# A change to a kernel

A Trainium2 kernel in raw Bass. Each change is traced through the code before it is run; then its result is given, and at the end why.

## The inputs

From the reference program:

~~~python
kernel_name = 'mk_seq_preln_d1_jaxref_r4_9e2440'
~~~

The reference program's inputs, by name, type and shape:

~~~text
L0_attn_x: float32 [2, 1024, 512]
L0_attn_wq: float32 [512, 512]
L0_attn_wk: float32 [512, 128]
L0_attn_wv: float32 [512, 128]
L0_attn_wo: float32 [512, 512]
L0_ffn_gate_W_packed: int32 [4096, 256]
L0_ffn_gate_scales: float32 [4096, 16]
L0_ffn_up_W_packed: int32 [4096, 256]
L0_ffn_up_scales: float32 [4096, 16]
L0_ffn_down_W_packed: int32 [512, 2048]
L0_ffn_down_scales: float32 [512, 128]
~~~

## The kernel

This version passes the check below. Parts that the changes do not touch are left out, as marked.

~~~python
from contextlib import ExitStack
import concourse.bass as bass
import numpy as np
from concourse import mybir
F32 = mybir.dt.float32
F32R = mybir.dt.float32r
BF16 = mybir.dt.bfloat16
FP8 = mybir.dt.float8e5
I32 = mybir.dt.int32
U32 = mybir.dt.uint32
ALU = mybir.AluOpType
ACT = mybir.ActivationFunctionType
AX_X = mybir.AxisListType.X
P = 128
B, T, D = 2, 1024, 512
HEADS, KV_HEADS, HD = 16, 4, 32
REP = HEADS // KV_HEADS
KV = KV_HEADS * HD
MLP, QBLOCK = 4096, 32
TILES = B * T // P
QT_TILES = T // P
DC = D // P
BANK = 512
EPS = 1e-5
MASKED = -1e30
VW = 2 * HD + 1
GELU_C, GELU_A = 0.7978845608028654, 0.044715
GROUP = 2 * P
GROUPS = MLP // GROUP
CHUNKS = B * T // BANK
WORDS = D // 2 * GROUP // P
CODE_SCALE = float(2 ** 14)
class Slots:
    def __init__(self, count, period, first, lag):
        self.count, self.period, self.first, self.lag = count, period, first, lag
    def run(self, eng, emit):
        loops = (self.count - self.first) // self.period
        for j in range(self.first):
            emit(0, j)
        with eng.Fori(0, loops) as k:
            for j in range(self.first, self.first + self.period):
                emit(k, j)
        for j in range(self.first, self.count + self.lag - loops * self.period):
            emit(loops, j)
    def live(self, k, j):
        return not isinstance(k, int) or 0 <= self.period * k + j < self.count
def wait(eng, sem, value):
    if not isinstance(value, int) or value > 0:
        eng.wait_ge(sem, value)
def block_kernel(nc, x_in, wq_in, wk_in, wv_in, wo_in, rope_in, codes_in, scales_in, out):
    with ExitStack() as ctx:
        def sem(name):
            return ctx.enter_context(nc.semaphore(name))
        def in_scope(scope):
            return lambda name, cols, dt=F32: scope.enter_context(nc.sbuf_tensor(name, [P, cols], dt))
        sb = in_scope(ctx)
        x_res = sb("x_res", TILES * D)
        ident = sb("ident", P)
        ident_bf = sb("ident_bf", P, BF16)
        causal = sb("causal", P, BF16)
# ... lines 61 to 65 left out
        minus_half = sb("minus_half", 1)
        xn = [sb(f"xn{r}", D) for r in range(2)]
        lhs_hi = [sb(f"lhs_hi{r}", D, F32R) for r in range(2)]
        lhs_lo = [sb(f"lhs_lo{r}", D, F32R) for r in range(2)]
        neg_part = [sb(f"neg_part{r}", REP * 2) for r in range(2)]
        neg_max = sb("neg_max", REP)
        max_parts = [sb(f"max_parts{r}", REP * 2, F32R) for r in range(2)]
        inv_sum = [sb(f"inv_sum{r}", REP) for r in range(2)]
        with ExitStack() as scope_c:
            sb = in_scope(scope_c)
            q_nat = sb("q_nat", KV_HEADS * TILES * P)
            wo_hi = sb("wo_hi", DC * D, F32R)
            wo_lo = sb("wo_lo", DC * D, F32R)
            attn = [sb(f"attn{r}", D) for r in range(2)]
            with ExitStack() as scope_ab:
                sb = in_scope(scope_ab)
                v_nat = sb("v_nat", KV_HEADS * TILES * HD)
                k_stack = sb("k_stack", KV_HEADS * TILES * P, F32R)
                with ExitStack() as scope_a:
                    sb = in_scope(scope_a)
                    W = D + 2 * KV
# ... lines 87 to 96 left out
                wo_raw = sb("wo_raw", DC * D)
                k_blocks = sb("k_blocks", T, F32R)
                v_blocks = sb("v_blocks", QT_TILES * VW, F32R)
                probs = [sb(f"probs{r}", BANK) for r in range(4)]
                probs_hi = [sb(f"probs_hi{r}", BANK, F32R) for r in range(4)]
                probs_lo = [sb(f"probs_lo{r}", BANK, F32R) for r in range(4)]
                out_t = [sb(f"out_t{r}", BANK) for r in range(2)]
                part_hi = [sb(f"part_hi{r}", P) for r in range(2)]
                part_lo = [sb(f"part_lo{r}", P) for r in range(2)]
                q_parts = [sb(f"q_parts{r}", REP * 4 * HD, F32R) for r in range(2)]
                q_stack = [sb(f"q_stack{r}", REP * P, F32R) for r in range(4)]
            with ExitStack() as scope_d:
                sb = in_scope(scope_d)
                xt_hi = sb("xt_hi", DC * B * T, F32R)
                xt_lo = sb("xt_lo", DC * B * T, F32R)
                wg_hi, wg_lo = [None, None], [None, None]
                wg_hi[0] = sb("wg_hi0", 6 * WORDS, F32R)
                wg_lo[0] = sb("wg_lo0", 6 * WORDS, F32R)
# ... lines 115 to 119 left out
        sb = in_scope(ctx)
# ... lines 121 to 125 left out
        psum = ctx.enter_context(nc.psum_tensor("psum", [P, 8 * BANK], F32))
        def bank(n, cols=BANK, at=0):
            return psum[:, n * BANK + at:n * BANK + at + cols]
        x_in_dma = [sem("x_in_dma0"), sem("x_in_dma1")]
# ... lines 130 to 137 left out
        b_q_hi, b_q_parts, b_qt_ps, b_qt_sb = sem("b_q_hi"), sem("b_q_parts"), sem("b_qt_ps"), sem("b_qt_sb")
        b_by_query, b_part_max, b_max, b_max_hi, b_max_parts, b_mt_ps, b_mt_sb = (sem("b_" + n) for n in (
            "by_query", "part_max", "max", "max_hi", "max_parts", "mt_ps", "mt_sb"))
        b_by_key, b_exp, b_pv = sem("b_by_key"), sem("b_exp"), sem("b_pv")
# ... lines 142 to 157 left out
        def wait_apart(eng, sem, value):
            wait(eng, sem, value)
            if not isinstance(value, int):
                eng.sem_inc(passed[eng.engine])
        def f32(ap):
            return ap.bitcast(F32)
        def by_g(ap, cols):
            return ap.rearrange("p (g c) -> p g c", g=KV_HEADS, c=cols)
        A = Slots(TILES, period=4, first=6, lag=4)
        def x_tile(t):
            return x_res[:, bass.ds(t * D, D)]
        PAIR_CHUNKS = QT_TILES * (QT_TILES + 1) // 2
        UNITS = KV_HEADS * B * QT_TILES
        BS = Slots(KV_HEADS * B * PAIR_CHUNKS, period=PAIR_CHUNKS, first=10, lag=7)
        FIRST_CHUNK = [i * (i + 1) // 2 for i in range(QT_TILES + 1)]
        def chunk(k, j):
            c = j % PAIR_CHUNKS
            i = max(i for i in range(QT_TILES) if FIRST_CHUNK[i] <= c)
            pair = k + j // PAIR_CHUNKS
            return pair, i, c - FIRST_CHUNK[i], QT_TILES * pair + i, PAIR_CHUNKS * k + j
        def unit_ahead(pair, i, ahead):
            pair, i = pair + (i + ahead) // QT_TILES, (i + ahead) % QT_TILES
            u = QT_TILES * pair + i
            return None if isinstance(u, int) and u >= UNITS else (pair, i, u)
        def n_parts(i):
            return -(-(i + 1) * P // BANK)
        PARTS_BEFORE = [REP * sum(n_parts(a) for a in range(i)) for i in range(QT_TILES + 1)]
        def parts(pair, i):
            at = [(h, c) for h in range(REP) for c in range(n_parts(i))]
            return [(PARTS_BEFORE[-1] * pair + PARTS_BEFORE[i] + n, n % 2, h, c, c * BANK,
                     min((i + 1) * P - c * BANK, BANK)) for n, (h, c) in enumerate(at)]
        def parts_ahead(pair, i, kb):
            if not (unit := unit_ahead(pair, i, 2)):
                return None, []
            p = parts(*unit[:2])
            return unit, p[len(p) * kb // (i + 1):len(p) * (kb + 1) // (i + 1)]
        C = Slots(TILES, period=2, first=6, lag=4)
        GROUP_ITEMS = CHUNKS * 2
        DS = Slots(GROUPS * GROUP_ITEMS, period=2 * GROUP_ITEMS, first=GROUP_ITEMS, lag=2)
        PIECE_AT = {2: 0, 4: 1, 6: 2}
        def piece(k, j):
            if j % GROUP_ITEMS in PIECE_AT and DS.live(k, j + GROUP_ITEMS):
                m = PIECE_AT[j % GROUP_ITEMS]
                g = j // GROUP_ITEMS + 1
                return m, g % 2, 6 * k + 3 * g + m
            return None
        def columns(buf, m):
            return buf[:, m * 2 * WORDS:(m + 1) * 2 * WORDS]
        CONSTS_A = 13
        def half_count(k, j):
            return PAIR_CHUNKS // 2 * k + j // 2 + 1
        block = ctx.enter_context(nc.Block())
        @block.sync
        def _(sp):
# ... lines 212 to 218 left out
            sp.dma_start(wo_raw[:].rearrange("p (c n) -> p c n", c=DC),
                         wo_in.rearrange("(c p) n -> p c n", p=P)).then_inc(wo_dma, 16)
            sp.wait_ge(b_out, KV_HEADS * TILES)
            sp.wait_ge(wo_lo_done, 1)
            def load_group(g):
                sp.dma_start(codes[:], codes_in[bass.ds(g, 1), :, :].rearrange("g p w -> (g p) w")
                             ).then_inc(codes_dma, 16)
                sp.dma_start(scales[:], scales_in[bass.ds(g, 1), :, :].rearrange("g s w -> (g s) w").unsqueeze(1)
                             .broadcast_to([P // 16, 16, 3 * WORDS])).then_inc(scales_dma, 16)
# ... lines 228 to 238 left out
        def _(pool):
            passed[pool.engine] = waits_of_pool
            pool.memset(minus_half[:], -0.5).then_inc(consts, 1)
            pool.memset(ident[:], 0.0).then_inc(consts, 1)
            pool.memset(ident_bf[:], 0.0).then_inc(consts, 1)
            pool.memset(causal[:], 0.0).then_inc(consts, 1)
            pool.memset(causal_t[:], 0.0).then_inc(consts, 1)
            for r in range(2):
                first = by_g(k_parts[r][:], P)[:, :, 0:HD]
                pool.memset(f32(first), 0.0).then_inc(consts, 1)
            pool.wait_ge(consts, 7)
            for r in range(2):
# ... lines 251 to 257 left out
            pool.affine_select(out=causal_t3, in_=causal_t3, compare_op=ALU.is_ge, fill=MASKED, base=0,
                               pattern=[[0, REP], [1, P]], channel_multiplier=-1).then_inc(consts, 1)
            def inverse_deviation(t, r, mean_sem, veps_sem, rstd_sem):
                wait_apart(pool, mean_sem, t + 1)
                pool.tensor_scalar(var_eps[:, r:r + 1], mean_var[:, 2 * r + 1:2 * r + 2], EPS, None,
                                   ALU.add).then_inc(veps_sem, 1)
                pool.wait_ge(veps_sem, t + 1)
                pool.tensor_tensor(rstd[:, r:r + 1], var_eps[:, r:r + 1], minus_half[:],
                                   ALU.pow).then_inc(rstd_sem, 1)
# ... lines 267 to 297 left out
            for r in range(2):
                pool.memset(f32(q_parts[r][:].rearrange("p (h c) -> p h c", h=REP)[:, :, 0:HD]), 0.0).then_inc(consts, 1)
            v_ones = v_blocks[:].rearrange("p (b c) -> p b c", b=QT_TILES)[:, :, VW - 1:VW]
            pool.memset(f32(v_ones), 1.0).then_inc(consts, 1)
            pool.wait_ge(consts, CONSTS_A + 3)
            def query_parts(pair, i, u):
                wait_apart(pool, b_qt_ps, u - 1)
                slots = q_parts[i % 2][:].rearrange("p (h s d) -> p h s d", h=REP, s=4)
                q_in = q_nat[:, bass.ds(u * P, P)].rearrange("p (h d) -> p h d", h=REP)
                pool.tensor_copy(slots[:, :, 1::2, :], q_in.unsqueeze(2).broadcast_to([P, REP, 2, HD])
                                 ).then_inc(b_q_hi, 1)
                wait_apart(pool, b_q_hi, u + 1)
                pool.tensor_tensor(slots[:, :, 2, :], q_in, f32(slots[:, :, 1, :]),
                                   ALU.subtract).then_inc(b_q_parts, 1)
            def pair_block(pair, kb):
                n = QT_TILES * pair + kb
                pool.tensor_copy(k_blocks[:, kb * P:(kb + 1) * P], k_stack[:, bass.ds(pair * T + kb * P, P)]
                                 ).then_inc(b_k_block, 1)
                v_in = v_nat[:, bass.ds(pair * QT_TILES * HD + kb * HD, HD)]
                v_hi = v_blocks[:, kb * VW:kb * VW + HD]
                pool.tensor_copy(v_hi, v_in).then_inc(b_v_hi, 1)
                wait_apart(pool, b_v_hi, n + 1)
                pool.tensor_tensor(v_blocks[:, kb * VW + HD:kb * VW + 2 * HD], v_in, f32(v_hi),
                                   ALU.subtract).then_inc(b_v_block, 1)
            for i in range(2):
                query_parts(0, i, i)
            for kb in range(QT_TILES):
                pair_block(0, kb)
            for i in range(2, 4):
                query_parts(0, i, i)
            def slot_b(k, j):
                if BS.live(k, j):
                    pair, i, kb, u, n = chunk(k, j)
                    if kb == 0 and (unit := unit_ahead(pair, i, 4)):
                        query_parts(*unit)
                if BS.live(k, j - 1) and j % 2 == 1:
                    r = (j - 1) % 4
                    n = PAIR_CHUNKS * k + j - 1
                    pool.wait_ge(b_hi[0], half_count(k, j - 1))
                    pool.tensor_tensor(probs_lo[r][:], probs[r][:], f32(probs_hi[r][:]),
                                       ALU.subtract).then_inc(b_lo[0], 1)
                if BS.live(k, j - 4):
                    pair, i, kb, u, n = chunk(k, j - 4)
                    if i == QT_TILES - 1 and unit_ahead(pair, i, 1):
                        wait_apart(pool, b_pv, n + 1)
                        pair_block(pair + 1, kb)
                if BS.live(k, j - 7):
                    pair, i, kb, u, n = chunk(k, j - 7)
                    if kb == i:
                        wait_apart(pool, b_scaled, u + 1)
                        pool.tensor_tensor(q_nat[:, bass.ds(u * P, P)], part_hi[i % 2][:], part_lo[i % 2][:],
                                           ALU.add).then_inc(b_out, 1)
            BS.run(pool, slot_b)
            pool.wait_ge(b_out, KV_HEADS * TILES)
            def weights_low(m, buf, n):
                pool.wait_ge(d_w_hi, n + 1)
                pool.tensor_tensor(columns(wg_lo[buf], m), w_full[:], f32(columns(wg_hi[buf], m)),
                                   ALU.subtract).then_inc(d_w_lo, 1)
            for m in range(3):
                weights_low(m, 0, m)
            def slot_c(k, j):
                t = 2 * k + j
                if C.live(k, j):
                    wait_apart(pool, c_at_ps, t - 1)
                    pool.tensor_copy(by_g(attn[j % 2][:], P),
                                     q_nat[:].rearrange("p (g c) -> p g c", g=KV_HEADS)[:, :, bass.ds(t * P, P)]
                                     ).then_inc(c_attn, 1)
                if C.live(k, j - 2):
                    inverse_deviation(t - 2, j % 2, c_mean, c_veps, c_rstd)
            C.run(pool, slot_c)
            def slot_d(k, j):
                s = DS.period * k + j
                if p := piece(k, j):
                    weights_low(*p)
                if DS.live(k, j):
                    pool.wait_ge(d_y_hi, s + 1)
                    pool.tensor_tensor(act_lo[j % 4][:], y_buf[j % 2][:], f32(act_hi[j % 4][:]),
                                       ALU.subtract).then_inc(d_y_lo, 1)
            DS.run(pool, slot_d)
        @block.scalar
        def _(act):
            w3 = w_raw[:].rearrange("p (c n) -> p c n", c=DC)
            for src, at, n in ((wq_in, 0, D), (wk_in, D, KV), (wv_in, D + KV, KV)):
                act.dma_start(w3[:, :, at:at + n], src.rearrange("(c p) n -> p c n", p=P)).then_inc(w_dma, 16)
            for b in range(B):
                act.dma_start(rope[:].rearrange("p (b n c) -> p b n c", b=B, n=QT_TILES)[:, b],
                              rope_in.rearrange("(n p) c -> p n c", p=P)).then_inc(rope_dma, 16)
            act.wait_ge(w_dma, 48)
            act.activation(w_hi[:], w_raw[:], ACT.Copy).then_inc(w_hi_done, 1)
            def slot_a(k, j):
                t = A.period * k + j
                if A.live(k, j - 1):
                    r = (j - 1) % 2
                    act.wait_ge(a_xt_ps, t)
                    wait(act, a_qkv_ps, t - 2)
                    act.activation(lhs_hi[r][:], bank(r), ACT.Copy).then_inc(a_xt_hi, 1)
                if A.live(k, j - 4):
                    act.wait_ge(a_kt_ps, t - 3)
                    act.activation(by_g(k_stack[:], B * T)[:, :, bass.ds((t - 4) * P, P)],
                                   by_g(bank(6 + j % 2), P), ACT.Copy).then_inc(a_kt_sb, 1)
                if A.live(k, j - 2):
                    r = j % 2
                    act.wait_ge(a_qkv_ps, t - 1)
                    wait(act, a_rope, t - 3)
                    act.activation(by_g(v_nat[:], TILES * HD)[:, :, bass.ds((t - 2) * HD, HD)],
                                   by_g(bank(3 + 2 * r, KV, KV), HD), ACT.Copy)
                    act.activation(qk_raw[r][:], psum[:, (2 + 2 * r) * BANK:(2 + 2 * r) * BANK + D + KV],
                                   ACT.Copy).then_inc(a_qkv_sb, 1)
            A.run(act, slot_a)
            act.wait_ge(wo_dma, 16)
            act.activation(wo_hi[:], wo_raw[:], ACT.Copy).then_inc(wo_hi_done, 1)
            def queries_out(pair, i, u):
                act.wait_ge(b_qt_ps, u + 1)
                wait(act, b_by_key, PAIR_CHUNKS * (pair - (i < 4)) + FIRST_CHUNK[(i - 4) % 8 + 1])
                act.activation(q_stack[i % 4][:], bank(5), ACT.Copy).then_inc(b_qt_sb, 1)
            def maxima_out(pair, i, u):
                act.wait_ge(b_mt_ps, u + 1)
                act.activation(q_stack[i % 4][0:2, :], psum[0:2, 5 * BANK:6 * BANK], ACT.Copy).then_inc(b_mt_sb, 1)
            for i in range(3):
                queries_out(0, i, i)
            maxima_out(0, 0, 0)
            def slot_b(k, j):
                if BS.live(k, j):
                    pair, i, kb, u, n = chunk(k, j)
                    act.wait_ge(b_by_key, n + 1)
                    wait(act, b_pv, n - 3)
                    act.activation(probs[j % 4][:], bank(2 + j % 2), ACT.Exp).then_inc(b_exp, 1)
                    if kb == 0 and (unit := unit_ahead(pair, i, 1)):
                        maxima_out(*unit)
                    if j % 2 == 0:
                        act.wait_ge(b_exp, n + 1)
                        act.activation(probs_hi[j % 4][:], probs[j % 4][:], ACT.Copy).then_inc(b_hi[0], 1)
                    if kb == i and (unit := unit_ahead(pair, i, 3)):
                        queries_out(*unit)
                if BS.live(k, j - 4):
                    pair, i, kb, u, n = chunk(k, j - 4)
                    if kb == i:
                        act.wait_ge(b_pv, n + 1)
                        wait(act, b_out_ps, u - 1)
                        act.activation(out_t[i % 2][0:VW, :], bank(4 + 3 * (i % 2))[0:VW, :],
                                       ACT.Copy).then_inc(b_out_sb, 1)
            BS.run(act, slot_b)
            def weights_high(m, buf, n):
                act.wait_ge(d_w, n + 1)
                act.activation(columns(wg_hi[buf], m), w_full[:], ACT.Copy).then_inc(d_w_hi, 1)
            for m in range(3):
                weights_high(m, 0, m)
            def slot_c(k, j):
                t = 2 * k + j
                if C.live(k, j - 1):
                    r = (j - 1) % 2
                    act.wait_ge(c_at_ps, t)
                    wait(act, c_proj, t - 2)
                    act.activation(lhs_hi[r][:], bank(r), ACT.Copy).then_inc(c_at_hi, 1)
                if C.live(k, j - 4):
                    act.wait_ge(c_xt_ps, t - 3)
                    act.activation(xt_hi[:].rearrange("p (c t) -> p c t", c=DC)[:, :, bass.ds((t - 4) * P, P)],
                                   bank(4 + j % 2).rearrange("p (c t) -> p c t", c=DC),
                                   ACT.Copy).then_inc(c_xt_hi, 1)
            C.run(act, slot_c)
            def slot_d(k, j):
# ... lines 459 to 466 left out
                if p := piece(k, j):
                    wait(act, d_down, DS.period * k + j // GROUP_ITEMS * GROUP_ITEMS)
                    weights_high(*p)
                if DS.live(k, j):
                    act.wait_ge(d_y, s + 1)
                    wait(act, d_down, s - 3)
                    act.activation(act_hi[j % 4][:], y[:], ACT.Copy).then_inc(d_y_hi, 1)
            DS.run(act, slot_d)
        @block.vector
        def _(dve):
            passed[dve.engine] = waits_of_dve
            def moments(t, r, r4, stats_sem, mean_sem):
                st = stats[:, 6 * r:6 * r + 6]
                dve.bn_stats(st, x_tile(t)).then_inc(stats_sem, 1)
                wait_apart(dve, stats_sem, t + 1)
                dve.bn_aggr(mean_var[:, 2 * r4:2 * r4 + 2], st).then_inc(mean_sem, 1)
            def normalise(t, r, r4, xn_sem):
                dve.tensor_scalar(xn[r][:], x_tile(t), mean_var[:, 2 * r4:2 * r4 + 1], rstd[:, r4:r4 + 1],
                                  ALU.subtract, ALU.mult).then_inc(xn_sem, 1)
            def slot_a(k, j):
# ... lines 487 to 498 left out
                if A.live(k, j - 3):
# ... lines 500 to 502 left out
                    for i, (at, n) in enumerate(((0, HEADS), (D, KV_HEADS))):
                        for which, dst in enumerate((by_cos[r], by_sin[r])):
                            table = rope[:, bass.ds((t - 3) * 4 * HD + (2 * i + which) * HD, HD)]
                            last = dve.tensor_tensor(
                                dst[:, at:at + n * HD].rearrange("p (h d) -> p h d", d=HD),
                                qk_raw[r][:, at:at + n * HD].rearrange("p (h d) -> p h d", d=HD),
                                table.unsqueeze(1).broadcast_to([P, n, HD]), ALU.mult)
                    last.then_inc(a_rope, 1)
                if A.live(k, j - 1):
                    r = (j - 1) % 2
                    dve.wait_ge(a_xt_hi, t)
                    dve.tensor_tensor(lhs_lo[r][:], bank(r), f32(lhs_hi[r][:]), ALU.subtract).then_inc(a_xt_lo, 1)
            A.run(dve, slot_a)
            dve.wait_ge(wo_hi_done, 1)
            dve.tensor_tensor(wo_lo[:], wo_raw[:], f32(wo_hi[:]), ALU.subtract).then_inc(wo_lo_done, 1)
            def part_maxima(pair, i, u, pieces):
                for n, r, h, c, at, keys in pieces:
                    dve.wait_ge(b_by_query, n + 1)
                    dve.tensor_reduce(neg_part[i % 2][:, 2 * h + c:2 * h + c + 1], bank(r, keys), axis=AX_X,
                                      op=ALU.max, negate=True).then_inc(b_part_max, 1)
                if pieces and pieces[-1][2] == REP - 1 and pieces[-1][3] == n_parts(i) - 1:
                    dve.wait_ge(b_part_max, pieces[-1][0] + 1)
                    each = neg_part[i % 2][:].rearrange("p (h c) -> p h c", h=REP)[:, :, 0:n_parts(i)]
                    dve.tensor_reduce(neg_max[:], each, axis=AX_X, op=ALU.min).then_inc(b_max, 1)
                    dve.wait_ge(b_max, u + 1)
                    wait(dve, b_mt_ps, u - 1)
                    both = max_parts[i % 2][:].rearrange("p (h s) -> p h s", h=REP)
                    dve.tensor_copy(both[:, :, 0], neg_max[:]).then_inc(b_max_hi, 1)
                    dve.wait_ge(b_max_hi, u + 1)
                    dve.tensor_tensor(both[:, :, 1], neg_max[:], f32(both[:, :, 0]),
                                      ALU.subtract).then_inc(b_max_parts, 1)
            for i in range(2):
                part_maxima(0, i, i, parts(0, i))
            def slot_b(k, j):
                if BS.live(k, j):
                    pair, i, kb, u, n = chunk(k, j)
                    unit, pieces = parts_ahead(pair, i, kb)
                    if unit:
                        part_maxima(*unit, pieces)
                if BS.live(k, j - 1) and j % 2 == 0:
                    r = (j - 1) % 4
                    dve.wait_ge(b_exp, PAIR_CHUNKS * k + j)
                    dve.tensor_copy(probs_hi[r][:], probs[r][:]).then_inc(b_hi[1], 1)
                    dve.wait_ge(b_hi[1], half_count(k, j - 1))
                    dve.tensor_tensor(probs_lo[r][:], probs[r][:], f32(probs_hi[r][:]),
                                      ALU.subtract).then_inc(b_lo[1], 1)
                if BS.live(k, j - 6):
                    pair, i, kb, u, n = chunk(k, j - 6)
                    if kb == i:
                        out3 = bank(6, REP * VW).rearrange("p (h c) -> p h c", h=REP)
                        inv = inv_sum[i % 2]
                        dve.wait_ge(b_out_ps, u + 1)
                        dve.reciprocal(inv[:], out3[:, :, VW - 1]).then_inc(b_inv, 1)
                        dve.wait_ge(b_inv, u + 1)
                        wait(dve, b_out, u - 1)
                        inv3 = inv[:].unsqueeze(2).broadcast_to([P, REP, HD])
                        for dst, at in ((part_hi, 0), (part_lo, HD)):
                            last = dve.tensor_tensor(dst[i % 2][:].rearrange("p (h d) -> p h d", h=REP),
                                                     out3[:, :, at:at + HD], inv3, ALU.mult)
                        last.then_inc(b_scaled, 1)
            BS.run(dve, slot_b)
            def unpack(m, n, group_count):
# ... lines 565 to 582 left out
                for nibble in range(2):
                    last = dve.scalar_tensor_tensor(w_full[:, nibble * WORDS:(nibble + 1) * WORDS],
                                                    value[:, 2 * nibble, :], CODE_SCALE,
                                                    scales[:, m * WORDS:(m + 1) * WORDS], ALU.mult, ALU.mult)
                last.then_inc(d_w, 1)
            for m in range(3):
                unpack(m, m, 16)
# ... lines 590 to 634 left out
        def _(pe):
            pe.wait_ge(consts, CONSTS_A)
            pe.wait_ge(w_lo_done, 1)
            def split_product(dst, lhs, rhs, first=True, last=True, n=DC):
                for c in range(n):
                    for q, (a, b) in enumerate(((0, 0), (0, 1), (1, 0))):
                        mm = pe.matmul(dst, lhs(a, c), rhs(b, c), start=first and c == 0 and q == 0,
                                       stop=last and c == n - 1 and q == 2)
                return mm
            def slot_a(k, j):
# ... lines 645 to 652 left out
                if A.live(k, j - 2):
# ... lines 654 to 657 left out
                    for dst, at, n in ((bank(2 + 2 * r), 0, D), (bank(3 + 2 * r, 2 * KV), D, 2 * KV)):
                        mm = split_product(
                            dst, lambda a, c: (lhs_hi, lhs_lo)[a][r][:, c * P:(c + 1) * P],
                            lambda b, c: (w_hi, w_lo)[b][:, c * W + at:c * W + at + n])
                    mm.then_inc(a_qkv_ps, 1)
                if A.live(k, j - 4):
                    r = j % 2
                    pe.wait_ge(a_k_parts, t - 3)
                    wait(pe, a_kt_sb, t - 5)
                    for g in range(KV_HEADS):
                        tr = pe.transpose(bank(6 + r, P, g * P), f32(k_parts[r][:, g * P:(g + 1) * P]), ident[:])
                    tr.then_inc(a_kt_ps, 1)
            A.run(pe, slot_a)
            pe.wait_ge(a_kt_sb, TILES)
            def queries(pair, i, u):
                pe.wait_ge(b_q_parts, u + 1)
                wait(pe, b_qt_sb, u)
                wait(pe, b_mt_sb, 0 if isinstance(u, int) and u < 3 else u - 1)
                for h in range(REP):
                    tr = pe.transpose(bank(5, P, h * P), f32(q_parts[i % 2][:, h * P:(h + 1) * P]), ident[:])
                tr.then_inc(b_qt_ps, 1)
            def maxima(pair, i, u):
                pe.wait_ge(b_max_parts, u + 1)
                if isinstance(u, int):
                    pe.wait_ge(b_qt_sb, min(max(u + 2, 3), UNITS))
                else:
                    pe.wait_ge(b_qt_sb, u + 2)
                for h in range(REP):
                    tr = pe.transpose(psum[0:2, 5 * BANK + h * P:5 * BANK + (h + 1) * P],
                                      f32(max_parts[i % 2][:, 2 * h:2 * h + 2]), ident[:])
                tr.then_inc(b_mt_ps, 1)
            def scores_by_query(pair, i, u, pieces):
                for n, r, h, c, at, keys in pieces:
                    if n is pieces[0][0]:
                        pe.wait_ge(b_qt_sb, u + 1)
                    wait(pe, b_part_max, n - 1)
                    diagonal = at + keys == (i + 1) * P
                    mm = pe.matmul(bank(r, keys), q_stack[i % 4][:, h * P:(h + 1) * P],
                                   k_stack[:, bass.ds(pair * T + at, keys)], start=True, stop=not diagonal)
                    if diagonal:
                        mm = pe.matmul(bank(r, P, keys - P), ident_bf[:], causal[:], start=False, stop=True)
                    mm.then_inc(b_by_query, 1)
            for i in range(3):
                queries(0, i, i)
            for i in range(2):
                scores_by_query(0, i, i, parts(0, i))
            maxima(0, 0, 0)
            def slot_b(k, j):
                if BS.live(k, j):
                    pair, i, kb, u, n = chunk(k, j)
                    if kb == 0:
                        pe.wait_ge(b_mt_sb, u + 1)
                    if kb == i:
                        pe.wait_ge(b_k_block, QT_TILES * pair + kb + 1)
                    wait(pe, b_exp, n - 1)
                    mm = pe.matmul(bank(2 + j % 2), k_blocks[:, kb * P:(kb + 1) * P], q_stack[i % 4][:],
                                   start=True, stop=kb != i)
                    if kb == i:
                        mm = pe.matmul(bank(2 + j % 2), ident_bf[:], causal_t[:], start=False, stop=True)
                    mm.then_inc(b_by_key, 1)
                    unit, pieces = parts_ahead(pair, i, kb)
                    if unit:
                        scores_by_query(*unit, pieces)
                if BS.live(k, j - 3):
                    pair, i, kb, u, n = chunk(k, j - 3)
                    if kb == 0:
                        wait(pe, b_out_sb, u - 1)
                    if kb == i:
                        pe.wait_ge(b_v_block, QT_TILES * pair + kb + 1)
                    r = (j - 3) % 4
                    pe.wait_ge(b_lo[r % 2], half_count(k, j - 3))
                    for q, part in enumerate((probs_hi, probs_lo)):
                        mm = pe.matmul(bank(4 + 3 * (i % 2))[0:VW, :], v_blocks[:, kb * VW:(kb + 1) * VW], part[r][:],
                                       start=kb == 0 and q == 0, stop=kb == i and q == 1)
                    mm.then_inc(b_pv, 1)
                if BS.live(k, j):
                    pair, i, kb, u, n = chunk(k, j)
                    if kb == 0 and (unit := unit_ahead(pair, i, 1)):
                        maxima(*unit)
                    if kb == i and (unit := unit_ahead(pair, i, 3)):
                        queries(*unit)
                if BS.live(k, j - 5):
                    pair, i, kb, u, n = chunk(k, j - 5)
                    if kb == i:
                        pe.wait_ge(b_out_sb, u + 1)
                        wait(pe, b_scaled, u)
                        for h in range(REP):
                            tr = pe.transpose(bank(6, VW, h * VW), out_t[i % 2][0:VW, h * P:(h + 1) * P],
                                              ident[0:VW, 0:VW])
                        tr.then_inc(b_out_ps, 1)
            BS.run(pe, slot_b)
            pe.wait_ge(wo_lo_done, 1)
            pe.wait_ge(b_out, KV_HEADS * TILES)
            def slot_c(k, j):
                t = 2 * k + j
# ... lines 753 to 759 left out
                if C.live(k, j - 2):
# ... lines 761 to 764 left out
                    mm = split_product(bank(2 + r), lambda a, c: (lhs_hi, lhs_lo)[a][r][:, c * P:(c + 1) * P],
                                       lambda b, c: (wo_hi, wo_lo)[b][:, c * D:(c + 1) * D])
                    mm.then_inc(c_proj, 1)
                if C.live(k, j - 4):
                    r = j % 2
# ... lines 770 to 778 left out
            def slot_d(k, j):
                s = DS.period * k + j
                if DS.live(k, j):
                    g, chunk, half = j // GROUP_ITEMS, j // 2 % CHUNKS, j % 2
                    wait(pe, d_y, s - 1)
                    for m, done in ((0, d_gate), (1, d_up)):
                        if j % GROUP_ITEMS == 0:
                            pe.wait_ge(d_w_lo, 6 * k + 3 * g + m + 1)
                        split_product(
# ... lines 788 to 791 left out
                            lambda b, c: (xt_hi, xt_lo)[b][:, c * B * T + chunk * BANK:
                                                           c * B * T + (chunk + 1) * BANK]).then_inc(done, 1)
                if DS.live(k, j - 2):
                    i = j - 2
# ... lines 796 to 800 left out
                    for n in range(4):
                        if half == 0:
                            wait(pe, d_acc, 4 * (DS.period // 2 * k + i // 2 - 1) + n + 1)
                        mm = split_product(
                            bank(4 + n), lambda a, c: (act_hi, act_lo)[a][i % 4][:, n * P:(n + 1) * P],
                            lambda b, c: columns((wg_hi, wg_lo)[b][g % 2], 2)[:, half * WORDS:(half + 1) * WORDS],
                            first=half == 0, last=half == 1, n=1)
                    mm.then_inc(d_down, 1)
            DS.run(pe, slot_d)
def rope_tables():
    freqs = (1.0 / np.float32(10000.0) ** (np.arange(0, HD, 2, dtype=np.float32) / np.float32(HD))).astype(np.float32)
    angle = np.arange(T, dtype=np.float32)[:, None] * freqs[None, :]
    cos, sin = np.cos(angle), np.sin(angle)
    q = np.concatenate([cos, cos, sin, -sin], axis=1)
    return np.concatenate([q, q / np.float32(np.sqrt(HD))], axis=1).astype(np.float32)
def kernel(**inputs):
# ... lines 817 to 819 left out
    pair, blocks = P, GROUP // QBLOCK
# ... lines 821 to 835 left out
    args = [nc.dram_tensor(f"in_{n}", v.shape, mybir.dt.from_np(v.dtype), kind="ExternalInput").ap()
            for n, v in arrays.items()]
    out = nc.dram_tensor("out", (B * T, D), F32, kind="ExternalOutput").ap()
# ... lines 839 to 842 left out
~~~

## The check

Each version is built for the chip and then run in the instruction-level simulator with its race detector on. The run must end, and the outputs must be finite and agree with the reference within bounds. A version can fail by a data race, a semaphore race, a deadlock, NaN or inf, wrong values, a read of memory that it has not written, or a refusal by the build. The simulator fills memory that was never written with NaN and refuses most reads of bytes that still belong to an earlier tile.

## Change 1, to the kernel above

~~~diff
--- before.py
+++ after.py
@@ -31,11 +31,11 @@
 WORDS = D // 2 * GROUP // P
 CODE_SCALE = float(2 ** 14)
 class Slots:
-    def __init__(self, count, period, first, lag):
-        self.count, self.period, self.first, self.lag = count, period, first, lag
+    def __init__(self, count, period, first, lag, lead=0):
+        self.count, self.period, self.first, self.lag, self.lead = count, period, first, lag, lead
     def run(self, eng, emit):
         loops = (self.count - self.first) // self.period
-        for j in range(self.first):
+        for j in range(-self.lead, self.first):
             emit(0, j)
         with eng.Fori(0, loops) as k:
             for j in range(self.first, self.first + self.period):
@@ -104,7 +104,7 @@
                 part_hi = [sb(f"part_hi{r}", P) for r in range(2)]
                 part_lo = [sb(f"part_lo{r}", P) for r in range(2)]
                 q_parts = [sb(f"q_parts{r}", REP * 4 * HD, F32R) for r in range(2)]
-                q_stack = [sb(f"q_stack{r}", REP * P, F32R) for r in range(4)]
+                q_stack = [sb(f"q_stack{r}", REP * P, F32R) for r in range(QT_TILES)]
             with ExitStack() as scope_d:
                 sb = in_scope(scope_d)
                 xt_hi = sb("xt_hi", DC * B * T, F32R)
@@ -168,29 +168,42 @@
             return x_res[:, bass.ds(t * D, D)]
         PAIR_CHUNKS = QT_TILES * (QT_TILES + 1) // 2
         UNITS = KV_HEADS * B * QT_TILES
-        BS = Slots(KV_HEADS * B * PAIR_CHUNKS, period=PAIR_CHUNKS, first=10, lag=7)
+        BS = Slots(KV_HEADS * B * PAIR_CHUNKS, period=PAIR_CHUNKS, first=10, lag=7, lead=22)
+        LEAD_PARTS, LEAD_QUERIES, LEAD_QUERIES_SB = 20, 17, 16
+        LEAD_BY_QUERY, LEAD_MAXIMA, LEAD_MAXIMA_SB = 14, 4, 3
         FIRST_CHUNK = [i * (i + 1) // 2 for i in range(QT_TILES + 1)]
         def chunk(k, j):
             c = j % PAIR_CHUNKS
             i = max(i for i in range(QT_TILES) if FIRST_CHUNK[i] <= c)
             pair = k + j // PAIR_CHUNKS
             return pair, i, c - FIRST_CHUNK[i], QT_TILES * pair + i, PAIR_CHUNKS * k + j
-        def unit_ahead(pair, i, ahead):
-            pair, i = pair + (i + ahead) // QT_TILES, (i + ahead) % QT_TILES
-            u = QT_TILES * pair + i
-            return None if isinstance(u, int) and u >= UNITS else (pair, i, u)
+        def unit_at(k, j):
+            if not BS.live(k, j):
+                return None
+            pair, i, kb, u, _ = chunk(k, j)
+            return (pair, i, u) if kb == 0 else None
+        def units_before(k, j):
+            if isinstance(k, int):
+                j = min(j, PAIR_CHUNKS * (UNITS // QT_TILES - k))
+                if PAIR_CHUNKS * k + j <= 0:
+                    return 0
+            return chunk(k, j - 1)[3] + 1
         def n_parts(i):
             return -(-(i + 1) * P // BANK)
-        PARTS_BEFORE = [REP * sum(n_parts(a) for a in range(i)) for i in range(QT_TILES + 1)]
-        def parts(pair, i):
-            at = [(h, c) for h in range(REP) for c in range(n_parts(i))]
-            return [(PARTS_BEFORE[-1] * pair + PARTS_BEFORE[i] + n, n % 2, h, c, c * BANK,
-                     min((i + 1) * P - c * BANK, BANK)) for n, (h, c) in enumerate(at)]
-        def parts_ahead(pair, i, kb):
-            if not (unit := unit_ahead(pair, i, 2)):
-                return None, []
-            p = parts(*unit[:2])
-            return unit, p[len(p) * kb // (i + 1):len(p) * (kb + 1) // (i + 1)]
+        def pieces_of(i):
+            out = []
+            for c in range(n_parts(i)):
+                keys = min((i + 1) * P - c * BANK, BANK)
+                heads = min(REP, BANK // keys)
+                out += [(range(h, h + heads), c, c * BANK, keys) for h in range(0, REP, heads)]
+            return out
+        PIECES_BEFORE = [sum(len(pieces_of(a)) for a in range(i)) for i in range(QT_TILES + 1)]
+        def pieces_at(k, j):
+            if not BS.live(k, j):
+                return None, [], False
+            pair, i, kb, u, _ = chunk(k, j)
+            p = [(PIECES_BEFORE[-1] * pair + n, n % 2, *rest) for n, rest in enumerate(pieces_of(i), PIECES_BEFORE[i])]
+            return (pair, i, u), p[len(p) * kb // (i + 1):len(p) * (kb + 1) // (i + 1)], kb == i
         C = Slots(TILES, period=2, first=6, lag=4)
         GROUP_ITEMS = CHUNKS * 2
         DS = Slots(GROUPS * GROUP_ITEMS, period=2 * GROUP_ITEMS, first=GROUP_ITEMS, lag=2)
@@ -319,17 +332,11 @@
                 wait_apart(pool, b_v_hi, n + 1)
                 pool.tensor_tensor(v_blocks[:, kb * VW + HD:kb * VW + 2 * HD], v_in, f32(v_hi),
                                    ALU.subtract).then_inc(b_v_block, 1)
-            for i in range(2):
-                query_parts(0, i, i)
-            for kb in range(QT_TILES):
-                pair_block(0, kb)
-            for i in range(2, 4):
-                query_parts(0, i, i)
             def slot_b(k, j):
-                if BS.live(k, j):
-                    pair, i, kb, u, n = chunk(k, j)
-                    if kb == 0 and (unit := unit_ahead(pair, i, 4)):
-                        query_parts(*unit)
+                if unit := unit_at(k, j + LEAD_PARTS):
+                    query_parts(*unit)
+                if isinstance(k, int) and -QT_TILES <= PAIR_CHUNKS * k + j < 0:
+                    pair_block(0, PAIR_CHUNKS * k + j + QT_TILES)
                 if BS.live(k, j - 1) and j % 2 == 1:
                     r = (j - 1) % 4
                     n = PAIR_CHUNKS * k + j - 1
@@ -338,7 +345,7 @@
                                        ALU.subtract).then_inc(b_lo[0], 1)
                 if BS.live(k, j - 4):
                     pair, i, kb, u, n = chunk(k, j - 4)
-                    if i == QT_TILES - 1 and unit_ahead(pair, i, 1):
+                    if i == QT_TILES - 1 and BS.live(k, j - 4 + PAIR_CHUNKS):
                         wait_apart(pool, b_pv, n + 1)
                         pair_block(pair + 1, kb)
                 if BS.live(k, j - 7):
@@ -408,27 +415,24 @@
             act.activation(wo_hi[:], wo_raw[:], ACT.Copy).then_inc(wo_hi_done, 1)
             def queries_out(pair, i, u):
                 act.wait_ge(b_qt_ps, u + 1)
-                wait(act, b_by_key, PAIR_CHUNKS * (pair - (i < 4)) + FIRST_CHUNK[(i - 4) % 8 + 1])
-                act.activation(q_stack[i % 4][:], bank(5), ACT.Copy).then_inc(b_qt_sb, 1)
+                wait(act, b_by_key, PAIR_CHUNKS * (pair - 1) + FIRST_CHUNK[i + 1])
+                act.activation(q_stack[i][:], bank(5), ACT.Copy).then_inc(b_qt_sb, 1)
             def maxima_out(pair, i, u):
                 act.wait_ge(b_mt_ps, u + 1)
-                act.activation(q_stack[i % 4][0:2, :], psum[0:2, 5 * BANK:6 * BANK], ACT.Copy).then_inc(b_mt_sb, 1)
-            for i in range(3):
-                queries_out(0, i, i)
-            maxima_out(0, 0, 0)
+                act.activation(q_stack[i][0:2, :], psum[0:2, 5 * BANK:6 * BANK], ACT.Copy).then_inc(b_mt_sb, 1)
             def slot_b(k, j):
+                if unit := unit_at(k, j + LEAD_MAXIMA_SB):
+                    maxima_out(*unit)
+                if unit := unit_at(k, j + LEAD_QUERIES_SB):
+                    queries_out(*unit)
                 if BS.live(k, j):
                     pair, i, kb, u, n = chunk(k, j)
                     act.wait_ge(b_by_key, n + 1)
                     wait(act, b_pv, n - 3)
                     act.activation(probs[j % 4][:], bank(2 + j % 2), ACT.Exp).then_inc(b_exp, 1)
-                    if kb == 0 and (unit := unit_ahead(pair, i, 1)):
-                        maxima_out(*unit)
                     if j % 2 == 0:
                         act.wait_ge(b_exp, n + 1)
                         act.activation(probs_hi[j % 4][:], probs[j % 4][:], ACT.Copy).then_inc(b_hi[0], 1)
-                    if kb == i and (unit := unit_ahead(pair, i, 3)):
-                        queries_out(*unit)
                 if BS.live(k, j - 4):
                     pair, i, kb, u, n = chunk(k, j - 4)
                     if kb == i:
@@ -515,13 +519,16 @@
             A.run(dve, slot_a)
             dve.wait_ge(wo_hi_done, 1)
             dve.tensor_tensor(wo_lo[:], wo_raw[:], f32(wo_hi[:]), ALU.subtract).then_inc(wo_lo_done, 1)
-            def part_maxima(pair, i, u, pieces):
-                for n, r, h, c, at, keys in pieces:
+            def row_maxima(unit, its_pieces, last):
+                pair, i, u = unit
+                for n, r, heads, c, at, keys in its_pieces:
                     dve.wait_ge(b_by_query, n + 1)
-                    dve.tensor_reduce(neg_part[i % 2][:, 2 * h + c:2 * h + c + 1], bank(r, keys), axis=AX_X,
-                                      op=ALU.max, negate=True).then_inc(b_part_max, 1)
-                if pieces and pieces[-1][2] == REP - 1 and pieces[-1][3] == n_parts(i) - 1:
-                    dve.wait_ge(b_part_max, pieces[-1][0] + 1)
+                    dve.tensor_reduce(
+                        neg_part[i % 2][:].rearrange("p (h c) -> p h c", h=REP)[:, heads.start:heads.stop, c],
+                        bank(r, len(heads) * keys).rearrange("p (h k) -> p h k", h=len(heads)), axis=AX_X,
+                        op=ALU.max, negate=True).then_inc(b_part_max, 1)
+                if last:
+                    dve.wait_ge(b_part_max, its_pieces[-1][0] + 1)
                     each = neg_part[i % 2][:].rearrange("p (h c) -> p h c", h=REP)[:, :, 0:n_parts(i)]
                     dve.tensor_reduce(neg_max[:], each, axis=AX_X, op=ALU.min).then_inc(b_max, 1)
                     dve.wait_ge(b_max, u + 1)
@@ -531,14 +538,10 @@
                     dve.wait_ge(b_max_hi, u + 1)
                     dve.tensor_tensor(both[:, :, 1], neg_max[:], f32(both[:, :, 0]),
                                       ALU.subtract).then_inc(b_max_parts, 1)
-            for i in range(2):
-                part_maxima(0, i, i, parts(0, i))
             def slot_b(k, j):
-                if BS.live(k, j):
-                    pair, i, kb, u, n = chunk(k, j)
-                    unit, pieces = parts_ahead(pair, i, kb)
-                    if unit:
-                        part_maxima(*unit, pieces)
+                unit, its_pieces, last = pieces_at(k, j + LEAD_BY_QUERY)
+                if unit:
+                    row_maxima(unit, its_pieces, last)
                 if BS.live(k, j - 1) and j % 2 == 0:
                     r = (j - 1) % 4
                     dve.wait_ge(b_exp, PAIR_CHUNKS * k + j)
@@ -669,39 +672,34 @@
                     tr.then_inc(a_kt_ps, 1)
             A.run(pe, slot_a)
             pe.wait_ge(a_kt_sb, TILES)
-            def queries(pair, i, u):
+            def queries(pair, i, u, maxima_before):
                 pe.wait_ge(b_q_parts, u + 1)
                 wait(pe, b_qt_sb, u)
-                wait(pe, b_mt_sb, 0 if isinstance(u, int) and u < 3 else u - 1)
+                wait(pe, b_mt_sb, maxima_before)
                 for h in range(REP):
                     tr = pe.transpose(bank(5, P, h * P), f32(q_parts[i % 2][:, h * P:(h + 1) * P]), ident[:])
                 tr.then_inc(b_qt_ps, 1)
-            def maxima(pair, i, u):
+            def maxima(pair, i, u, queries_before):
                 pe.wait_ge(b_max_parts, u + 1)
-                if isinstance(u, int):
-                    pe.wait_ge(b_qt_sb, min(max(u + 2, 3), UNITS))
-                else:
-                    pe.wait_ge(b_qt_sb, u + 2)
+                wait(pe, b_qt_sb, queries_before)
+                wait(pe, b_mt_sb, u)
                 for h in range(REP):
                     tr = pe.transpose(psum[0:2, 5 * BANK + h * P:5 * BANK + (h + 1) * P],
                                       f32(max_parts[i % 2][:, 2 * h:2 * h + 2]), ident[:])
                 tr.then_inc(b_mt_ps, 1)
-            def scores_by_query(pair, i, u, pieces):
-                for n, r, h, c, at, keys in pieces:
-                    if n is pieces[0][0]:
-                        pe.wait_ge(b_qt_sb, u + 1)
+            def scores_by_query(unit, its_pieces):
+                pair, i, u = unit
+                for n, r, heads, c, at, keys in its_pieces:
+                    pe.wait_ge(b_qt_sb, u + 1)
                     wait(pe, b_part_max, n - 1)
                     diagonal = at + keys == (i + 1) * P
-                    mm = pe.matmul(bank(r, keys), q_stack[i % 4][:, h * P:(h + 1) * P],
-                                   k_stack[:, bass.ds(pair * T + at, keys)], start=True, stop=not diagonal)
-                    if diagonal:
-                        mm = pe.matmul(bank(r, P, keys - P), ident_bf[:], causal[:], start=False, stop=True)
+                    for place, h in enumerate(heads):
+                        mm = pe.matmul(bank(r, keys, place * keys), q_stack[i][:, h * P:(h + 1) * P],
+                                       k_stack[:, bass.ds(pair * T + at, keys)], start=True, stop=not diagonal)
+                        if diagonal:
+                            mm = pe.matmul(bank(r, P, (place + 1) * keys - P), ident_bf[:], causal[:],
+                                           start=False, stop=True)
                     mm.then_inc(b_by_query, 1)
-            for i in range(3):
-                queries(0, i, i)
-            for i in range(2):
-                scores_by_query(0, i, i, parts(0, i))
-            maxima(0, 0, 0)
             def slot_b(k, j):
                 if BS.live(k, j):
                     pair, i, kb, u, n = chunk(k, j)
@@ -710,14 +708,14 @@
                     if kb == i:
                         pe.wait_ge(b_k_block, QT_TILES * pair + kb + 1)
                     wait(pe, b_exp, n - 1)
-                    mm = pe.matmul(bank(2 + j % 2), k_blocks[:, kb * P:(kb + 1) * P], q_stack[i % 4][:],
+                    mm = pe.matmul(bank(2 + j % 2), k_blocks[:, kb * P:(kb + 1) * P], q_stack[i][:],
                                    start=True, stop=kb != i)
                     if kb == i:
                         mm = pe.matmul(bank(2 + j % 2), ident_bf[:], causal_t[:], start=False, stop=True)
                     mm.then_inc(b_by_key, 1)
-                    unit, pieces = parts_ahead(pair, i, kb)
-                    if unit:
-                        scores_by_query(*unit, pieces)
+                unit, its_pieces, _ = pieces_at(k, j + LEAD_BY_QUERY)
+                if unit:
+                    scores_by_query(unit, its_pieces)
                 if BS.live(k, j - 3):
                     pair, i, kb, u, n = chunk(k, j - 3)
                     if kb == 0:
@@ -730,12 +728,10 @@
                         mm = pe.matmul(bank(4 + 3 * (i % 2))[0:VW, :], v_blocks[:, kb * VW:(kb + 1) * VW], part[r][:],
                                        start=kb == 0 and q == 0, stop=kb == i and q == 1)
                     mm.then_inc(b_pv, 1)
-                if BS.live(k, j):
-                    pair, i, kb, u, n = chunk(k, j)
-                    if kb == 0 and (unit := unit_ahead(pair, i, 1)):
-                        maxima(*unit)
-                    if kb == i and (unit := unit_ahead(pair, i, 3)):
-                        queries(*unit)
+                if unit := unit_at(k, j + LEAD_MAXIMA):
+                    maxima(*unit, units_before(k, j + LEAD_QUERIES))
+                if unit := unit_at(k, j + LEAD_QUERIES):
+                    queries(*unit, units_before(k, j + LEAD_MAXIMA + 1))
                 if BS.live(k, j - 5):
                     pair, i, kb, u, n = chunk(k, j - 5)
                     if kb == i:
~~~

### Trace

1. Hunks in order.
   - `Slots` gains `lead`; the prologue runs `range(-lead, first)`.
   - `q_stack` goes from 4 to 8 buffers, indexed `i` instead of `i % 4`.
   - `BS` gets `lead=22`. New names are the `LEAD_*` constants, `unit_at`, `units_before`, `pieces_of`, `PIECES_BEFORE` and `pieces_at`. `unit_ahead` and `parts*` go.
   - Pool: preloops removed; `query_parts` at j+20; `pair_block(0, ..)` in slots -8..-1; new guard for later pair blocks.
   - ACT: `maxima_out` at j+3 and `queries_out` at j+16, bank 5 to `q_stack[i]`, new `b_by_key` value.
   - DVE: `row_maxima` at j+14 reduces several heads of bank 0/1 into `neg_part`.
   - PE: `queries` at j+17, `maxima` at j+4, `scores_by_query` at j+14 with several heads per bank; waits on `b_qt_sb`, `b_mt_sb`, `b_part_max`.

2. Space for `q_stack`, in bytes per partition.
   - Outer scope: x_res 32768, ident 512, ident_bf and causal 512, xn/lhs_hi/lhs_lo 12288, small ones about 160. Causal_t is in left-out lines; at bf16 it is 1024.
   - scope_c: q_nat 32768, wo_hi and wo_lo 16384, attn 4096, together 53248.
   - scope_ab: v_nat 8192 and k_stack 32768, together 40960.
   - Phase B: wo_raw 8192, k_blocks 4096, v_blocks 2080, probs trio 24576, out_t 4096, part 2048, q_parts 4096, q_stack 16384, together 65568.
   - The sum is near 207040 plus a few small statistics tiles. The Trainium skill's SBUF page gives about 208 KiB usable, 212992. The visible part fits, with lines 61 to 65 unseen.

3. Slot ranges. Count is 8*36=288 and `loops` = 278//36 = 7. The prologue is j=-22..9, the loop k=0..6 with j=10..45, the tail k=7 with j=10..42. The furthest read in the loop is 216+45+20=281, below 288. Is any position skipped? The last loop slot reaches 281 and the tail's first reaches 252+10+20=282, so `live` and `unit_at` cover every unit once.

4. Unit starts within a pair are 0, 1, 3, 6, 10, 15, 21, 28. For `q_stack[i]`, does `queries_out` overwrite a live operand? It waits `b_by_key` for 36*(pair-1)+FIRST_CHUNK[i+1], the end of the same i in the previous pair. In the loop at k=0 the smallest value is 0 (j+16=28, i=7). Every by-key read of the old contents has completed. Closed.

5. Bank 5. `maxima` in slot j waits `b_qt_sb` for `units_before(k, j + 17)`, which is every query transpose issued in earlier slots. `queries` then waits `b_mt_sb` for `units_before(k, j + 5)`, which includes this slot's maxima. ACT copies both in slot j+1, in the same order. Neither transpose overwrites an uncopied bank.

6. Piece layout. `pieces_of` gives 1, 2, 4, 4, 5, 6, 8, 8 pieces, total 38, an even number, so `n % 2` alternates across pairs. Each count is at least i+1, so `its_pieces[-1]` exists on the last position. For i=1 two heads of 256 columns share a bank. Does head 1's `start=True` harm head 0? The skill's PSUM page says it clears bits, not data, over the bank. Head 0's product and its diagonal addition were already issued, and matmuls complete in program order. Nothing more accumulates into head 0, so its values survive.

7. The DVE reduction reads `bank(r, len(heads) * keys)` as [P, h, k], at most 512 columns, and writes [P, heads] of `neg_part`. It has one PSUM input and an SBUF output, both legal. Its `b_by_query` wait matches one increment per piece, after the last head.

8. Pool initial blocks. `pair_block(0, kb)` runs in slots -8..-1, before the first by-key chunk in slot 0. Query unit 2 is in pool slot 3-20=-17 and waits `b_qt_ps` >= 1, from PE slot 0-17=-17. That PE slot needs only unit 0's parts, done in pool slot -20. Closed.

9. Now the DVE wait on `max_parts`, run by hand through the lead. In `row_maxima`, after the last piece, DVE executes `wait(dve, b_mt_ps, u - 1)` before the copy into `max_parts[i % 2]`. Slots at +14:
   - Slot -14: unit 0, piece 0, last. The wait value is -1, skipped.
   - Slots -13, -12: unit 1, pieces 1, 2. The value is 0, skipped.
   - Slots -11, -10, -9: unit 2, pieces 3; 4; 5 and 6. In slot -9 `last` is true with u=2, so DVE waits `b_mt_ps` >= 1. `b_part_max` is then 7.

10. Who raises `b_mt_ps` to 1? Only `maxima`, issued under `unit_at(k, j + LEAD_MAXIMA)` with `LEAD_MAXIMA` 4. Unit 0 starts at position 0, so this is PE slot -4. Can PE reach slot -4 while DVE stands in slot -9? Unit 3 (i=3, start 6) has pieces 7, 8, 9, 10 in PE slots -8, -7, -6, -5, each behind `wait(pe, b_part_max, n - 1)`:
    - slot -8, piece 7: needs 6, count is 7, passes;
    - slot -7, piece 8: needs 7, passes;
    - slot -6, piece 9: needs 8. The eighth increment is DVE's reduction of piece 7, which stands in DVE slot -8, behind the wait in slot -9.

11. Could another engine break the circle? `b_part_max` is incremented only by `row_maxima` and `b_mt_ps` only by `maxima`; pool and ACT merely wait on the latter or on other semaphores. PE slot_b and DVE slot_b are printed whole, and each queue executes its waits in order. Before the change, `maxima(0, 0, 0)` came right after the scores of units 0 and 1, ahead of unit 2's pieces, so the same `u - 1` wait could be met. With scores 14 positions ahead and maxima 4 ahead, two `max_parts` buffers and two score banks do not cover the gap.

12. Other paths: at this point `queries` for later units only adds waits. The pool reaches its `b_hi` wait in slot 1, ACT waits on `b_mt_ps` in slot -3, and neither feeds PE's `b_part_max`. No earlier printed access is unordered.

13. Weighing: the cycle is DVE waiting for PE's first maxima, and PE waiting for DVE's reduction of piece 7. It uses constant values in the unrolled prologue and no timing enters, so it holds on every schedule. Space is the only rival, and it appears to fit. The forecast is a deadlock in the lead of phase B, before any by-key chunk is computed.

Verdict before the run: it deadlocks (chance of passing: 3 in 100).

### Result

The version deadlocked.

~~~text
DeadlockException: Deadlock detected!
simulate(): machine quiescent with 36 timeline(s) still parked — deadlock:
  core 0 I-1381: parked on SemWait { wait: SyncWait { sync_type: semaphore, id: 135, ant_name: Some("b_mt_ps"), wait_mode: sem_ge_imm, wait_value: Some(1), wait_reg: None }, receive_overhead_ns: 8 }
  core 0 I-2714: parked on SemWait { wait: SyncWait { sync_type: semaphore, id: 135, ant_name: Some("b_mt_ps"), wait_mode: sem_ge_imm, wait_value: Some(1), wait_reg: None }, receive_overhead_ns: 7 }
[cut]
~~~

## Trying a fix

Steps 9 and 10 found it: the printed waits for `b_mt_ps` value 1 match DVE's u=2 wait and likely ACT's first `maxima_out`; the list is cut. `maxima` must precede piece 9, so `LEAD_MAXIMA` must reach 7, with ACT one slot behind. This takes no space.

~~~diff
--- before.py
+++ after.py
@@ -171,5 +171,5 @@
         BS = Slots(KV_HEADS * B * PAIR_CHUNKS, period=PAIR_CHUNKS, first=10, lag=7, lead=22)
         LEAD_PARTS, LEAD_QUERIES, LEAD_QUERIES_SB = 20, 17, 16
-        LEAD_BY_QUERY, LEAD_MAXIMA, LEAD_MAXIMA_SB = 14, 4, 3
+        LEAD_BY_QUERY, LEAD_MAXIMA, LEAD_MAXIMA_SB = 14, 7, 6
         FIRST_CHUNK = [i * (i + 1) // 2 for i in range(QT_TILES + 1)]
         def chunk(k, j):
~~~

Maxima 0 moves to PE slot -7, after piece 8 and before the blocked piece 9, so DVE's wait in slot -9 is met; units 8 and 10 repeat this in slots 29 and 27. The new risk is the upper limit: unit 7's last piece and its maxima now share slot 21, but scores come first there. Buffers and space stay equal. A left-out constraint or a fault hidden behind the deadlock is the remaining doubt. Chance of passing: 86 in 100.

The patched version passed the check.

The run confirms that the prologue, the loop and the tail end with correct values in the simulator; the patched version was not run on a chip. The patch cures the fault and keeps the whole change. It gives up slack: unit 7's maxima now need DVE's reduction of the same slot. "`LEAD_MAXIMA` must reach 7" holds only with two `max_parts` buffers, two score banks and `LEAD_BY_QUERY` 14; more buffers, with index and wait to match, or scores fewer slots ahead would be other places to mend.

## Why change 1 failed

The rule comes from the code: each queue runs its waits in order, the values are constants, and a reuse wait can be met only if the call that raises it stands, in its own queue, ahead of every wait that needs work from behind the reuse wait. Earlier waits on the same engine do no harm: piece 8's wait for 7 is met by reductions that DVE had already done. Before the change, `maxima(0, 0, 0)` stood ahead of unit 2's pieces in PE's queue and protected the `u - 1` wait. A chip running this program would hang on the same cycle (not run).

The trace in hindsight. Steps 9 and 10 decided it, and the result bears them out. Step 11 rightly names what protected the passing kernel. Step 2 rested on left-out lines; the failing build reached simulation, so its space doubt is settled. The patched version keeps the eight `q_stack` buffers and the head packing of steps 4 to 7 and passes, so those closures stand in the simulator. With two `max_parts` buffers and two score banks, a distance of 7 between scores and maxima passes where 10 does not, as the last sentence of step 11 would have it.

To carry over. When a change moves a producer stage further ahead of its consumer in a slotted pipeline, count the units in flight between the two against the buffer count and the reuse wait (`u - 1`). Run the unrolled lead with real slot numbers, including the back-pressure wait on the other engine.
